# A change to a kernel

A Trainium2 kernel in raw Bass for eight cores. Each change is traced through the code before it is run; then its result is given, and at the end why.

## The inputs

From the reference program:

~~~python
kernel_name = 'mk_seq_preln_d1_jaxref_1024_9a1183'
def setup_inputs(seed: int = 0):
    np.random.seed(seed)
    _w = jnp.asarray
    def _L0_attn_setup():
        import jax, jax.numpy as jnp
        import numpy as np
        SCALE = 1024 ** (-0.5)
        key = jax.random.key(seed)
        ks = jax.random.split(key, 5)
        b, s, d = (4, 4096, 1024)
        x = jax.random.normal(ks[0], (b, s, d), dtype=jnp.float32)
        w_std = (2.0 / (d + d)) ** 0.5
        Wq = jax.random.normal(ks[1], (d, d), dtype=jnp.float32) * w_std
        Wk = jax.random.normal(ks[2], (d, d), dtype=jnp.float32) * w_std
        Wv = jax.random.normal(ks[3], (d, d), dtype=jnp.float32) * w_std
        Wr = jax.random.normal(ks[4], (d, d), dtype=jnp.float32) * w_std
        return {'x': x, 'Wq': Wq, 'Wk': Wk, 'Wv': Wv, 'Wr': Wr}
    _L0_attn_in = _L0_attn_setup()
    def _L0_ffn_setup():
        import jax, jax.numpy as jnp
        import numpy as np
        DIM = 1024
        MOE_INTER = 1024
        SHARED_INTER = 1024
        N_EXPERTS = 6
        TOP_K = 2
        ROUTE_SCALE = 1.0
        B, S = (8, 4096)
        STD = 0.02 / np.sqrt(DIM)
        STD_I = 0.02 / np.sqrt(MOE_INTER)
        key = jax.random.key(seed)
        ks = jax.random.split(key, 10)
        inp = {'x': jax.random.normal(ks[0], (B, S, DIM), dtype=jnp.float32), 'gate_w': jax.random.normal(ks[1], (N_EXPERTS, DIM), dtype=jnp.float32) * STD, 'gate_b': jnp.zeros((N_EXPERTS,), dtype=jnp.float32), 'ew1': jax.random.normal(ks[2], (N_EXPERTS, MOE_INTER, DIM), dtype=jnp.float32) * STD, 'ew2': jax.random.normal(ks[3], (N_EXPERTS, DIM, MOE_INTER), dtype=jnp.float32) * STD_I, 'ew3': jax.random.normal(ks[4], (N_EXPERTS, MOE_INTER, DIM), dtype=jnp.float32) * STD, 'fc1': jax.random.normal(ks[5], (SHARED_INTER, DIM), dtype=jnp.float32) * STD, 'fc2': jax.random.normal(ks[6], (SHARED_INTER, DIM), dtype=jnp.float32) * STD, 'fc3': jax.random.normal(ks[7], (DIM, SHARED_INTER), dtype=jnp.float32) * STD_I}
        return inp
    _L0_ffn_in = _L0_ffn_setup()
    _d = {
        "L0_attn_x": _L0_attn_in["x"],
        "L0_attn_Wq": _L0_attn_in["Wq"],
        "L0_attn_Wk": _L0_attn_in["Wk"],
        "L0_attn_Wv": _L0_attn_in["Wv"],
        "L0_attn_Wr": _L0_attn_in["Wr"],
        "L0_ffn_gate_w": _L0_ffn_in["gate_w"],
        "L0_ffn_gate_b": _L0_ffn_in["gate_b"],
        "L0_ffn_ew1": _L0_ffn_in["ew1"],
        "L0_ffn_ew2": _L0_ffn_in["ew2"],
        "L0_ffn_ew3": _L0_ffn_in["ew3"],
        "L0_ffn_fc1": _L0_ffn_in["fc1"],
        "L0_ffn_fc2": _L0_ffn_in["fc2"],
        "L0_ffn_fc3": _L0_ffn_in["fc3"],
    }
    _x0 = _d["L0_attn_x"]
    _d["L0_attn_x"] = jax.random.normal(jax.random.fold_in(jax.random.key(seed), 1), (8, 4096, 1024), dtype=_x0.dtype)
    del _x0
    return _d
~~~

## The kernel

This version passes the check below. Parts that the changes do not touch are left out, as marked.

~~~python
import numpy as np
import ml_dtypes
from contextlib import ExitStack
import concourse.bass as bass
import concourse.mybir as mybir
from concourse.bass_utils import run_bass_kernel_spmd
F32 = mybir.dt.float32
BF16 = mybir.dt.bfloat16
I32 = mybir.dt.int32
U32 = mybir.dt.uint32
AX = mybir.AxisListType.X
OP = mybir.AluOpType
AF = mybir.ActivationFunctionType
DM = 1024
NC_K = DM // 128
NE = 6
S = 4096
NT = S // 128
NSLAB = NT // 4
# ... lines 20 to 27 stand in the diff
C_IOTA = 4
C_REV = C_IOTA + 194
C_EB = C_REV + 6
C_N = C_EB + 6
def build_program():
    nc = bass.Bass("TRN2", target_bir_lowering=False)
    x_in = nc.dram_tensor("x", [S, DM], F32, kind="ExternalInput").ap()
    xt_in = nc.dram_tensor("xt", [NT, 128, DM], F32, kind="ExternalInput").ap()
    wq_in = nc.dram_tensor("wq", [DM, DM], F32, kind="ExternalInput").ap()
    wk_in = nc.dram_tensor("wk", [DM, DM], F32, kind="ExternalInput").ap()
    wvt_in = nc.dram_tensor("wvt", [DM, DM], F32, kind="ExternalInput").ap()
    wr_in = nc.dram_tensor("wr", [DM, DM], F32, kind="ExternalInput").ap()
    gwt_in = nc.dram_tensor("gwt", [DM, 8], F32, kind="ExternalInput").ap()
    gbt_in = nc.dram_tensor("gbt", [128, NE], F32, kind="ExternalInput").ap()
    ew13_in = nc.dram_tensor("ew13", [NE * 128, 2 * NC_K * DM], F32,
                             kind="ExternalInput").ap()
    ew2_in = nc.dram_tensor("ew2", [NE * 128, NC_K * DM], F32,
                            kind="ExternalInput").ap()
    fc_in = [nc.dram_tensor(f"fc{i}t", [DM, DM], F32, kind="ExternalInput").ap()
# ... lines 47 to 52 left out
    out_hbm = nc.dram_tensor("out", [S + 128, DM], F32, kind="ExternalOutput").ap()
    rows_hbm = nc.dram_tensor("ln2_rows", [S + 128, DM], BF16, kind="Internal").ap()
    list_hbm = nc.dram_tensor("tok_list", [128 * LCOL, 2], F32, kind="Internal").ap()
    t13_hbm = nc.dram_tensor("ew13_bf", [NE * 128, 2 * NC_K * DM], BF16,
                             kind="Internal").ap()
    t2_hbm = nc.dram_tensor("ew2_bf", [NE * 128, NC_K * DM], BF16,
                            kind="Internal").ap()
    def wsrc(w):
        return w.rearrange("(c p) f -> p c f", p=128)
    es = ExitStack()
    with es:
        sb = lambda n, shp, dt: es.enter_context(nc.sbuf_tensor(n, shp, dt))
        sem = lambda n: es.enter_context(nc.semaphore(n))
        def overlay(specs):
            st = ExitStack()
            got = [st.enter_context(nc.sbuf_tensor(n, [128, w], dt))
                   for n, w, dt in specs]
            st.close()
            return got
# ... lines 72 to 75 left out
        gbt = sb("gbt_sb", [128, NE], F32)
        gw_bf = sb("gw_bf", [128, NC_K * 8], BF16)
        r32 = sb("r32", [128, NT], F32)
        rstd = sb("rstd", [128, NT], F32)
        cols = sb("cols", [128, 64], F32)
        gkf = sb("gkf", [128, 8], F32)
        rzc_t = [sb("rzc0", [128, 1], BF16), sb("rzc1", [128, 1], BF16)]
        ft0, ft1 = sb("ft0", [128, 72], F32), sb("ft1", [128, 72], F32)
        ft2, ft3 = sb("ft2", [128, 72], F32), sb("ft3", [128, 72], F32)
        widx, tidx = sb("widx", [128, 72], U32), sb("tidx", [128, 72], U32)
        tw, endc = sb("tw", [128, 72], F32), sb("endc", [128, 8], F32)
        nti, ntf = sb("nti", [128, 8], I32), sb("ntf", [128, 8], F32)
# ... lines 88 to 118 stand in the diff
            ("rzb0", 128, BF16), ("rzb1", 128, BF16), ("junk", DM, BF16)])
        hb, s0, s1, *ln2 = overlay(
            [("hb", 9 * 512, BF16), ("silu0", 512, F32), ("silu1", 512, F32)]
            + [(f"ln2_{i}", DM, BF16) for i in range(4)])
        _h, lg, th, pr, ea, eb, oh1, oh2, m4, posi, pay, adr, ohs, cx = overlay([
            ("h_pad", 9 * 512 + 2048, BF16), ("lg", NCOL, F32), ("th", NCOL, F32),
            ("pr", NCOL, F32), ("ea", NCOL, F32), ("eb", NCOL, F32), ("oh1", NCOL, F32),
            ("oh2", NCOL, F32), ("m4", 4 * NT, F32), ("posi", 6 * NT, I32),
            ("pay", 4 * NT, F32), ("adr", 2 * NT, U32), ("ohs", NCOL, BF16),
            ("cx", NCOL + NE, BF16)])
        ht0, ht1, ht2, _h2, sR, g0, g1, g2, gt0, gt1 = overlay([
# ... lines 130 to 132 left out
        es.enter_context(nc.sbuf_tensor("region_w", [128, 11 * DM + 768], BF16))
        fc = [fc0, fc1, fc2]
        p_b, e_b, w_b, rzb = [p0, p1], [e0, e1], [w0, w1], [rzb0, rzb1]
        silu_b = [s0, s1]
        g_b, gt_b, ht_b = [g0, g1, g2], [gt0, gt1, gt2, gt3], [ht0, ht1, ht2]
        hr_b, y_b = [hr0, hr1], [yb0, yb1, yb2]
        w13 = [wA13, wB13, wC13]
        w2 = [wA2, wB2, wC2]
        v8 = lambda w: w[:].rearrange("p (c f) -> p c f", c=NC_K)
        wq_v, wk_v, wp_v, wvt_v, wr_v = v8(wq), v8(wk), v8(wp), v8(wvt), v8(wr)
        fc_v = [v8(w) for w in fc]
        xT_v = xT[:].rearrange("p (i c t) -> p i c t", i=NT, c=NC_K)
# ... lines 145 to 151 left out
        v6 = lambda b: b[:].rearrange("p (q e) -> p q e", e=NE)
# ... lines 153 to 167 left out
        Pm = [es.enter_context(nc.psum_tensor(f"P{i}", [128, DM], F32)) for i in range(3)]
        ph = ExitStack()
        GQ = ph.enter_context(nc.psum_tensor("GQ", [128, DM], F32))
        ph.close()
        ph = ExitStack()
        gkP = ph.enter_context(nc.psum_tensor("gkP", [128, 8], F32))
        ph.close()
        TB = es.enter_context(nc.psum_tensor("TB", [128, DM], BF16))
        pg = es.enter_context(nc.psum_tensor("pg", [128, 512], F32))
        hbank = lambda n: Pm[1 + n // 2][:, (n % 2) * 512:(n % 2 + 1) * 512]
        s_ident, s_tri, s_cst = sem("s_ident"), sem("s_tri"), sem("s_cst")
        s_gbt, s_gw, s_pay = sem("s_gbt"), sem("s_gw"), sem("s_pay")
        s_wq = [sem(f"s_wq{i}") for i in range(4)]
        s_wk, s_wv, s_wr = sem("s_wk"), sem("s_wv"), sem("s_wr")
        s_fc = [sem(f"s_fc{i}") for i in range(3)]
        s_xt = [sem(f"s_xt{i}") for i in range(11)]
        s_x = [sem(f"s_xrow{i}") for i in range(4)]
        s_zst, s_li, s_cv, s_lsc, s_ll = (sem("s_zst"), sem("s_li"), sem("s_cv"),
                                          sem("s_lsc"), sem("s_ll"))
        s_l2 = [sem(f"s_lrow{i}") for i in range(4)]
        s_w13 = [sem(f"s_wone{i}") for i in range(3)]
        s_w2 = [sem(f"s_wtwo{i}") for i in range(3)]
        s_g = [sem(f"s_g{i}") for i in range(3)]
        s_gt = [sem(f"s_gt{i}") for i in range(4)]
        s_ht = [sem(f"s_ht{i}") for i in range(3)]
        s_ys = sem("s_ys")
        s_vself, s_aself, s_gself = sem("s_vself"), sem("s_aself"), sem("s_gself")
        s_ones, s_zero = sem("s_ones"), sem("s_zero")
        s_wqc, s_wkc, s_cmk, s_pf = sem("s_wqc"), sem("s_wkc"), sem("s_cmk"), sem("s_pf")
        s_mv, s_sum, s_nm, s_r32 = sem("s_mv"), sem("s_sum"), sem("s_nm"), sem("s_r32")
        s_nb, s_exp, s_rz, s_rzb = sem("s_nb"), sem("s_exp"), sem("s_rz"), sem("s_rzb")
        s_gqb, s_rzc, s_wk2 = sem("s_gqb"), sem("s_rzc"), sem("s_wk2")
        s_vsum, s_nmv, s_wvc = sem("s_vsum"), sem("s_nmv"), sem("s_wvc")
        s_gkf, s_wrs, s_fe, s_rstd = sem("s_gkf"), sem("s_wrs"), sem("s_fe"), sem("s_rstd")
        s_x1, s_mv2, s_nb2, s_norm = sem("s_x1"), sem("s_mv2"), sem("s_nb2"), sem("s_norm")
        s_evt, s_silu, s_hb, s_ye = sem("s_evt"), sem("s_silu"), sem("s_hb"), sem("s_ye")
        s_lg, s_th, s_oh, s_pos = sem("s_lg"), sem("s_th"), sem("s_oh"), sem("s_pos")
        s_tab, s_sel = sem("s_tab"), sem("s_sel")
        s_rsilu, s_hrow, s_yev = sem("s_rsilu"), sem("s_hrow"), sem("s_yev")
        t_cm, t_q, t_gq, t_k, t_gk = (sem("t_cm"), sem("t_q"), sem("t_gq"), sem("t_k"),
                                      sem("t_gk"))
        t_f, t_r, t_tr, t_g, t_rank, t_cnt = (sem("t_f"), sem("t_r"), sem("t_tr"),
                                              sem("t_g"), sem("t_rank"), sem("t_cnt"))
        t_h1, t_h3, t_y = sem("t_h1"), sem("t_h3"), sem("t_y")
        t_r1, t_r3, t_ry = sem("t_r1"), sem("t_r3"), sem("t_ry")
        CMK_AT = 20
        uq = lambda i: 1 + i if i < CMK_AT else 2 + i
        UCMK = 1 + CMK_AT
        uk = lambda j: NT + 2 + j
# ... lines 217 to 225 stand in the diff
        tile_of = lambda n: FIRST[ORDER[n]] + step_of[n]
        with nc.Block() as block:
            @block.sync
            def _(y):
                y.dma_start(out=cst[:], in_=cst_in).then_inc(s_cst, 16)
                for i in range(4):
                    y.dma_start(out=xr[i][:], in_=x_in[i*128:(i+1)*128, :]
                                ).then_inc(s_x[i], 16)
                y.dma_start(out=ident[:], in_=ident_in).then_inc(s_ident, 16)
                y.dma_start(out=tri[:], in_=tri_in).then_inc(s_tri, 16)
                y.dma_start(out=gbt[:], in_=gbt_in).then_inc(s_gbt, 16)
                for i in range(4, NT):
                    y.wait_ge(s_r32, i - 3)
# ... lines 239 to 241 left out
                y.dma_start(out=out_hbm[S:S + 128, :], in_=zero[:]).then_inc(s_zst, 16)
# ... lines 243 to 245 left out
                            in_=list_in.rearrange("(p n) two -> p (n two)", p=128)
                            ).then_inc(s_li, 16)
                def x_load(n):
                    if n >= NX:
                        y.wait_ge(s_os[n % NX], 16 * (n // NX))
                        y.wait_ge(s_norm, n - NX + 1)
                    y.dma_start(out=xs[n % NX][:], in_=x_in[n*128:(n+1)*128, :]
                                ).then_inc(s_sl[n % NX], 16)
                def row_store(n):
# ... lines 255 to 278 stand in the diff
                        x_load(n + NX - 2)
# ... lines 280 to 293 stand in the diff
                    y.wait_ge(s_hrow, n + 1)
                    if n >= 3:
                        y.wait_ge(t_ry, n - 2)
                    else:
                        y.wait_ge(t_y, 8 * NSLAB)
                    y.dma_start_transpose(out=ht_v[n % 3], in_=hr_b[n % 2][:]
                                          ).then_inc(s_ht[n % 3], 16)
                for s in range(NSLAB):
                    if s == 4:
                        y.wait_ge(s_lsc, 16 * 2 * NT)
                        y.dma_start(
                            out=lst[:],
                            in_=list_hbm.rearrange("(p n) two -> p (n two)", p=128)
                            ).then_inc(s_ll, 16)
# ... lines 308 to 320 stand in the diff
                        g_turn(n + 3)
                    h_turn(n)
            @block.gpsimd
            def _(g):
                g.dma_start(out=gw_v[:, :, 0:8],
                            in_=gwt_in.rearrange("(c p) f -> p c f", p=128)
                            ).then_inc(s_gw, 16)
                for k in range(4):
                    g.dma_start(out=wq_v[:, 2*k:2*k+2, :],
                                in_=wsrc(wq_in)[:, 2*k:2*k+2, :]).then_inc(s_wq[k], 16)
# ... lines 331 to 355 left out
                g.dma_start(out=wk[:], in_=wsrc(wk_in)).then_inc(s_wk, 16)
# ... lines 357 to 359 left out
                for i in range(NT):
# ... lines 361 to 370 left out
                    if CMK_AT < i <= CMK_AT + 8:
                        c = i - CMK_AT - 1
                        g.wait_ge(s_cmk, 1)
                        g.tensor_tensor(out=wk_v[:, c, :], in0=wk_v[:, c, :], in1=cmk[:],
                                        op=OP.subtract).then_inc(s_wkc, 1)
                    if i == 22:
                        g.dma_start(out=wvt[:], in_=wsrc(wvt_in)).then_inc(s_wv, 16)
                    if i == 26:
                        g.dma_start(out=wr[:], in_=wsrc(wr_in)).then_inc(s_wr, 16)
# ... lines 380 to 394 stand in the diff
                        g.wait_ge(t_gk, j - 1)
                    g.tensor_tensor(out=w_b[j % 2][:], in0=p_b[j % 2][:],
                                    in1=e_b[j % 2][:], op=OP.mult).then_inc(s_wk2, 1)
                    c = (j - 6) // 3
                    if (j - 6) % 3 or not 0 <= c < NC_K:
                        continue
                    g.wait_ge(s_vsum, c + 1)
# ... lines 402 to 408 stand in the diff
                    p = n % 3
                    g.wait_ge(s_mv2, n + 1)
                    if n >= 3:
                        g.wait_ge(s_norm, n - 2)
                    k = step(g.tensor_scalar(out=vtmp, in0=mv[p][:, 1:2],
                                             scalar1=1e-5, scalar2=1.0, op0=OP.add,
                                             op1=OP.mult))
                    g.wait_ge(s_gself, k)
                    k = step(g.tensor_tensor(out=r2[p], in0=vtmp, in1=neghalf,
                                             op=OP.pow))
                    g.wait_ge(s_gself, k)
                    g.tensor_scalar(out=nb2[p], in0=mv[p][:, 0:1], scalar1=r2[p],
# ... lines 421 to 437 stand in the diff
                    g.indirect_dma_start(
# ... lines 439 to 444 stand in the diff
                    g.indirect_dma_start(
                        out=w13[k][:], out_offset=None, in_=t13_hbm,
                        in_offset=bass.IndirectOffsetOnAxis(ap=widx[:, i:i+1], axis=0),
                        bounds_check=last_row, oob_is_err=False
                        ).then_inc(s_w13[k], 16)
                def load2(n):
                    k, i = ORDER[n], tile_of(n)
                    g.indirect_dma_start(
                        out=w2[k][:], out_offset=None, in_=t2_hbm,
                        in_offset=bass.IndirectOffsetOnAxis(ap=widx[:, i:i+1], axis=0),
                        bounds_check=last_row, oob_is_err=False
                        ).then_inc(s_w2[k], 16)
                later = lambda n: next((m for m in range(n + 1, NTILE)
                                        if ORDER[m] == ORDER[n]), None)
# ... lines 459 to 461 left out
                    if n >= 3:
                        g.wait_ge(s_gt[(n - 3) % 4], 16 * ((n - 3) // 4 + 1))
                    g.indirect_dma_start(
                        out=g_b[n % 3][:], out_offset=None, in_=rows_hbm,
                        in_offset=bass.IndirectOffsetOnAxis(ap=tidx[:, t:t+1], axis=0)
                        ).then_inc(s_g[n % 3], 16)
                def y_scatter(n):
                    t = tile_of(n)
                    g.wait_ge(s_yev, n + 1)
# ... lines 471 to 478 stand in the diff
                        in_=y_b[n % 3][:], in_offset=None, compute_op=OP.add
# ... lines 480 to 503 stand in the diff
                        g_rows(n + 5)
                    if later(n) is not None:
                        g.wait_ge(t_r3, n + 1)
                        load13(later(n))
                    if n >= 2 and later(n - 2) is not None:
                        g.wait_ge(t_ry, n - 1)
                        load2(later(n - 2))
                    if n >= 3:
                        y_scatter(n - 3)
                for n in range(NTILE - 3, NTILE):
                    y_scatter(n)
                g.wait_ge(s_ys, 16 * NTILE)
            @block.tensor
            def _(t):
# ... lines 518 to 534 left out
                for i in range(NT):
# ... lines 536 to 549 left out
                    for c in range(NC_K):
                        if i == 0:
                            t.wait_ge(s_wqc, c + 1)
                        for h in range(2):
                            ins = t.matmul(Pm[u % 3][:, h*512:(h+1)*512],
                                           xT_v[:, i, c, :],
# ... lines 556 to 571 left out
                for j in range(NT):
                    u = uk(j)
                    t.wait_ge(s_pf, u - 2)
                    for h in range(2):
                        for c in range(NC_K):
                            ins = t.matmul(Pm[u % 3][:, h*512:(h+1)*512],
                                           xT_v[:, j, c, :],
# ... lines 579 to 592 left out
                for c in range(NC_K):
                    t.wait_ge(s_wrs, c + 1)
                    for n in range(4):
# ... lines 596 to 598 left out
                        if c == NC_K - 1:
                            ins.then_inc(t_f, 1)
                for n in range(4, 16):
                    if n >= 6:
                        t.wait_ge(s_fe, n - 5)
# ... lines 604 to 607 left out
                    ins.then_inc(t_f, 1)
                def r_mm(n):
                    if n >= 3:
                        t.wait_ge(s_x1, n - 2)
                    for h in range(2):
                        for c in range(NC_K):
                            if n == 0 and h == 0:
                                t.wait_ge(s_fe, max(12, 2 * c + 2))
                            ins = t.matmul(rbank(n)[:, h*512:(h+1)*512], xT_v[:, n, c, :],
# ... lines 617 to 619 left out
                def turn(n):
                    t.wait_ge(s_norm, n + 1)
# ... lines 622 to 630 left out
                def gate(n):
# ... lines 632 to 634 left out
                    for c in range(NC_K):
                        ins = t.matmul(pg[:, NE*n:NE*n+NE], xT_v[:, n, c, :],
                                       gw_v[:, c, 0:NE],
# ... lines 638 to 643 left out
                    if n >= 3:
                        gate(n - 3)
                def h_mm(s, j):
                    m = 8 * s + j
                    if m == 0:
                        t.wait_ge(s_fc[0], 16)
                        t.wait_ge(s_fc[1], 16)
                    if m < 2:
                        t.wait_ge(s_x1, NT - 2 + m)
                    else:
# ... lines 654 to 660 stand in the diff
                        t.wait_ge(s_hb, m - 1)
# ... lines 662 to 668 stand in the diff
                    t.wait_ge(s_hb, 8 * s + 8)
                    if s == 0:
                        t.wait_ge(s_fc[2], 16)
                        t.wait_ge(s_x1, NT)
                    for k in range(8):
                        tt, h = k // 2, k % 2
                        if 8 * s + k >= 2:
                            t.wait_ge(s_ye, 8 * s + k - 1)
                        for j in range(NC_K):
                            ins = t.matmul(Pm[0][:, h*512:(h+1)*512],
                                           chunk(s, j)[:, tt*128:(tt+1)*128],
                                           fc_v[2][:, j, h*512:(h+1)*512],
                                           start=(j == 0), stop=(j == NC_K - 1))
                        ins.then_inc(t_y, 1)
                def layer1(n):
                    k = ORDER[n]
                    t.wait_ge(s_gt[n % 4], 16 * (n // 4 + 1))
                    t.wait_ge(s_w13[k], 16 * (step_of[n] + 1))
                    for m in range(2):
                        if n == 0:
                            t.wait_ge(s_hb, 8 * NSLAB - 1 + m)
# ... lines 690 to 698 left out
                def layer2(n):
                    k = ORDER[n]
                    t.wait_ge(s_ht[n % 3], 16 * (n // 3 + 1))
                    t.wait_ge(s_w2[k], 16 * (step_of[n] + 1))
                    if n == 0:
                        t.wait_ge(s_ye, 8 * NSLAB)
                    else:
                        t.wait_ge(s_yev, n)
                    for h in range(2):
                        for j in range(NC_K):
                            ins = t.matmul(Pm[0][:, h*512:(h+1)*512],
                                           ht_v[n % 3][:, j, :],
                                           w2_v[k][:, j, h*512:(h+1)*512],
                                           start=(j == 0), stop=(j == NC_K - 1))
                    ins.then_inc(t_ry, 1)
                for s in range(NSLAB):
                    for j in range(NC_K):
# ... lines 716 to 721 left out
                        if s == 1 and j == 1:
                            t.wait_ge(s_oh, 1)
                            t.wait_ge(s_tri, 16)
                            t.matmul(pg[:, 192:384], tri[:], ohs[:], start=True, stop=False)
                            t.matmul(pg[:, 192:384], ones_bf[:], cx[:, 0:NCOL],
                                     start=False, stop=True)
                            t.matmul(pg[:, 384:390], ones_bf[:], cx[:, NCOL:NCOL+NE],
                                     start=True, stop=True).then_inc(t_rank, 1)
                        if s > 0 and j == 0:
                            y_mm(s - 1)
# ... lines 732 to 739 stand in the diff
            @block.vector
            def _(v):
                own = [0]
                def step(ins):
                    own[0] += 1
                    ins.then_inc(s_vself, 1)
                    return own[0]
                def chain(ins):
                    v.wait_ge(s_vself, step(ins))
# ... lines 749 to 754 left out
                def ln1_stats(i):
                    v.wait_ge(s_x[i % 4], 16 * (i // 4 + 1))
                    if i >= 3:
                        v.wait_ge(s_r32, i - 2)
# ... lines 759 to 778 left out
                for i in range(NT):
# ... lines 780 to 786 left out
                    v.wait_ge(s_r32, i + 1)
# ... lines 788 to 837 left out
                for n in range(16):
                    a, h = n // 2, n % 2
                    v.wait_ge(t_f, n + 1)
                    v.tensor_tensor(out=wp_v[:, a, h*512:(h+1)*512],
                                    in0=Pm[(n // 2) % 3][:, h*512:(h+1)*512],
                                    in1=wq_v[:, a, h*512:(h+1)*512], op=OP.add
                                    ).then_inc(s_fe, 1)
                v.wait_ge(s_rstd, 1)
                def x1_stats(n):
                    xb = xs[n % NX]
                    v.wait_ge(s_sl[n % NX], 16 * (n // NX + 1))
                    v.wait_ge(t_r, n + 1)
                    v.scalar_tensor_tensor(out=xb[:], in0=rbank(n)[:],
                                           scalar=rstd[:, n:n+1], in1=xb[:],
                                           op0=OP.mult, op1=OP.add).then_inc(s_x1, 1)
                    v.wait_ge(s_x1, n + 1)
# ... lines 854 to 856 left out
                tiles = lambda ap: ap.unsqueeze(2).to_broadcast([128, NT, NE])
                experts = lambda ap: ap.unsqueeze(1).to_broadcast([128, NT, NE])
                def route_a():
# ... lines 860 to 863 left out
                    v.tensor_tensor(out=v6(lg), in0=pg[:, 0:NCOL].rearrange(
                        "p (q e) -> p q e", e=NE), in1=experts(gbt[:]), op=OP.add
                        ).then_inc(s_lg, 1)
                def first_of(src, top, hot):
# ... lines 868 to 871 left out
                    chain(v.tensor_tensor(out=v6(eb), in0=v6(ea),
                                          in1=experts(cst[:, C_REV:C_REV+NE]),
# ... lines 874 to 877 left out
                def route_b():
                    v.wait_ge(s_th, 1)
                    chain(v.tensor_scalar(out=pr[:], in0=th[:], scalar1=0.5, scalar2=0.5,
                                          op0=OP.mult, op1=OP.add))
                    first_of(pr, 0, oh1)
                def route_c():
                    chain(v.scalar_tensor_tensor(out=pr[:], in0=oh1[:], scalar=-4.0,
                                                 in1=pr[:], op0=OP.mult, op1=OP.add))
                    first_of(pr, NT, oh2)
                def route_d():
                    chain(v.tensor_tensor(out=ea[:], in0=oh1[:], in1=oh2[:], op=OP.add))
                    chain(v.tensor_copy(out=ohs[:], in_=ea[:]))
                    a, b = ea, eb
                    for d in (1, 2, 4, 8, 16):
                        w = NE * d
                        v.tensor_copy(out=b[:, 0:w], in_=a[:, 0:w])
                        chain(v.tensor_tensor(out=b[:, w:NCOL], in0=a[:, w:NCOL],
                                              in1=a[:, 0:NCOL-w], op=OP.add))
                        a, b = b, a
                    chain(v.memset(cx[:, 0:NE], 0.0))
                    v.tensor_copy(out=cx[:, NE:NCOL+NE], in_=a[:]).then_inc(s_oh, 1)
                    chain(v.scalar_tensor_tensor(out=m4[:, 2*NT:3*NT], in0=m4[:, 0:NT],
                                                 scalar=1e-8, in1=m4[:, NT:2*NT],
                                                 op0=OP.add, op1=OP.add))
# ... lines 902 to 907 left out
                def place():
                    v.wait_ge(t_rank, 1)
                    v.wait_ge(s_oh, 1)
                    chain(v.tensor_tensor(out=v6(ea), in0=pg[:, NCOL:2*NCOL].rearrange(
                        "p (q e) -> p q e", e=NE),
                        in1=experts(cst[:, C_EB:C_EB+NE]), op=OP.add))
# ... lines 914 to 923 left out
                    v.scalar_tensor_tensor(out=adr[:], in0=posi[:, 2*NT:4*NT],
                                           scalar=float(LCOL), in1=posi[:, 4*NT:6*NT],
                                           op0=OP.mult, op1=OP.add).then_inc(s_pos, 1)
                iota = lambda n: cst[:, C_IOTA:C_IOTA + n]
                def tables_a():
                    chain(v.tensor_scalar(out=nti[:, 0:6], in0=pg[:, 384:390], scalar1=127.0,
                                          scalar2=None, op0=OP.add))
# ... lines 931 to 934 left out
                    for e in range(1, NE):
                        chain(v.tensor_tensor(out=endc[:, e:e+1], in0=endc[:, e-1:e],
                                              in1=ntf[:, e:e+1], op=OP.add))
                def tables_b():
# ... lines 939 to 943 left out
                    for e in range(1, NE):
                        v.scalar_tensor_tensor(out=ft0[:], in0=iota(72),
                                               scalar=endc[:, e:e+1], in1=ft0[:],
                                               op0=OP.is_ge, op1=OP.add)
# ... lines 948 to 953 left out
                def tables_c():
                    chain(v.scalar_tensor_tensor(out=ft2[:], in0=ft0[:], scalar=float(NT),
                                                 in1=iota(72), op0=OP.mult, op1=OP.add))
# ... lines 957 to 961 left out
                    chain(v.tensor_scalar(out=ft0[:], in0=ft0[:], scalar1=float(NE - 1),
# ... lines 963 to 965 left out
                    for i in FIRST[1:]:
                        v.memset(ft1[:, i:i+1], 1.0)
                    chain(v.tensor_scalar(out=ft3[:], in0=ft0[:], scalar1=128.0,
                                          scalar2=ccol(C_P4096), op0=OP.mult, op1=OP.add))
                    v.scalar_tensor_tensor(out=widx[:], in0=ft1[:], scalar=-4096.0,
                                           in1=ft3[:], op0=OP.mult, op1=OP.add
# ... lines 972 to 984 left out
                                                 op1=OP.mult, accum_out=self_[:, 0:1]))
                    v.tensor_copy(out=tidx[:, i:i+1], in_=self_[:, 0:1]
                                  ).then_inc(s_sel, 1)
                def h_mult(s, j):
                    v.wait_ge(s_silu, 8 * s + j + 1)
                    v.wait_ge(t_h3, 8 * s + j + 1)
                    if 8 * s + j >= 9:
                        v.wait_ge(t_y, 8 * ((8 * s + j - 9) // 8 + 1))
                    v.tensor_tensor(out=chunk(s, j), in0=silu_b[j % 2][:],
# ... lines 994 to 1006 stand in the diff
                    v.wait_ge(t_r3, n + 1)
                    if n >= 2:
                        v.wait_ge(s_ht[(n - 2) % 3], 16 * ((n - 2) // 3 + 1))
                    v.tensor_tensor(out=hr_b[n % 2][:], in0=sR[:], in1=Pm[2][:],
                                    op=OP.mult).then_inc(s_hrow, 1)
                n_sel = [0]
                def next_select(s):
                    if s >= 5:
                        select(n_sel[0])
# ... lines 1016 to 1018 left out
                for s in range(NSLAB):
# ... lines 1020 to 1033 left out
                for k in range(8):
                    y_add(NSLAB - 1, k)
                    next_select(NSLAB - 1)
                for n in range(1, NTILE):
                    hr_mult(n)
                    if n_sel[0] < NTILE:
                        next_select(NSLAB)
            @block.scalar
            def _(s_):
# ... lines 1043 to 1049 left out
                def root(n, src, scale):
                    if n:
                        s_.wait_ge(s_r32, n)
                    chain(s_.activation(out=lnv, in_=src, func=AF.Ln, bias=ccol(C_EPS),
                                        scale=scale))
                    s_.activation(out=r32[:, n:n+1], in_=lnv, func=AF.Exp,
                                  bias=ccol(C_NL32), scale=-0.5).then_inc(s_r32, 1)
# ... lines 1057 to 1115 left out
                def norm(n):
# ... lines 1117 to 1121 left out
                    s_.activation(out=ln2[n % 4][:], in_=xs[n % NX][:], func=AF.Identity,
                                  bias=nb2[p], scale=r2[p]).then_inc(s_norm, 1)
# ... lines 1124 to 1143 left out
                for s in range(NSLAB):
# ... lines 1145 to 1157 left out
                for n in range(NTILE):
# ... lines 1159 to 1161 left out
                    else:
                        s_.wait_ge(s_hb, 8 * NSLAB)
# ... lines 1164 to 1167 left out
                y_scale(NTILE - 2)
                y_scale(NTILE - 1)
# ... lines 1170 to 1175 left out
def make_in_maps(L0_attn_x, L0_attn_Wq, L0_attn_Wk, L0_attn_Wv, L0_attn_Wr,
# ... lines 1177 to 1183 left out
    gbt = np.tile(f32(L0_ffn_gate_b).reshape(1, NE), (128, 1))
    blocked = lambda a: T2(a).reshape(NE, NC_K, 128, DM).transpose(0, 2, 1, 3)
# ... lines 1186 to 1192 left out
    cst[:, C_REV:C_REV + NE] = NE - np.arange(NE)
    cst[:, C_EB:C_EB + NE] = np.arange(NE) * S
# ... lines 1195 to 1199 left out
    shared = {"wq": f32(L0_attn_Wq), "wk": f32(L0_attn_Wk),
              "wvt": T2(L0_attn_Wv), "wr": f32(L0_attn_Wr),
              "gwt": gwt, "gbt": np.ascontiguousarray(gbt),
              "ew13": np.ascontiguousarray(ew13.reshape(NE * 128, 2 * NC_K * DM)),
              "ew2": np.ascontiguousarray(
                  blocked(L0_ffn_ew2).reshape(NE * 128, NC_K * DM)),
# ... lines 1206 to 1221 left out
~~~

## The check

Each version is built for the chip and then run in the instruction-level simulator with its race detector on. The run must end, and the outputs must be finite and agree with the reference within bounds. A version can fail by a data race, a semaphore race, a deadlock, NaN or inf, wrong values, a read of memory that it has not written, or a refusal by the build. The simulator fills memory that was never written with NaN and refuses most reads of bytes that still belong to an earlier tile.

## Change 1, to the kernel above

~~~diff
--- before.py
+++ after.py
@@ -20,8 +20,10 @@
 NTILE = 2 * NT + NE - 1
 NX = 12
 NCOL = NT * NE
-ORDER = [0, 1] * 3 + [0, 1, 2] * 17 + [0, 2] * 6
-FIRST = [0, 26, 46]
+ORDER = [0, 0, 1, 0, 1] + [0, 1, 2] * 20 + [2, 0, 2, 2]
+FIRST = [0, 24, 46]
+SLABS = [5, 6, 7, 4, 3, 2, 1, 0]
+KEPT = 12
 LCOL = NE * NT + 1
 LN32 = float(np.log(32.0))
 C_EPS, C_NL32, C_P4096 = 0, 1, 2
@@ -88,31 +90,32 @@
         selj, self_ = sb("selj", [128, LCOL], F32), sb("self", [128, 2], F32)
         lst = sb("lst", [128, 2 * LCOL], F32)
         xT = overlay([("xT", NT * DM, BF16)])[0]
-        wB13, wB2, yb0, yb1, yb2, hr0, hr1 = overlay([
-            ("wB13", 2 * NC_K * DM, BF16), ("wB2", NC_K * DM, BF16),
+        yb0, yb1, yb2, hr0, hr1, wB13, wB2 = overlay([
             ("yb0", DM, F32), ("yb1", DM, F32), ("yb2", DM, F32),
-            ("hr0", DM, BF16), ("hr1", DM, BF16)])
+            ("hr0", DM, BF16), ("hr1", DM, BF16),
+            ("wB13", 2 * NC_K * DM, BF16), ("wB2", NC_K * DM, BF16)])
         es.enter_context(nc.sbuf_tensor("region_x", [128, NT * DM], BF16))
-        wq, wk = overlay([("wq_sb", NC_K * DM, BF16), ("wk_sb", NC_K * DM, BF16)])
-        fc0, wp = overlay([("fc0", NC_K * DM, BF16), ("wp", NC_K * DM, BF16)])
-        _a, *ys = overlay([("a_pad", NC_K * DM, BF16)]
-                          + [(f"ys{i}", DM, F32) for i in range(4)])
+        wq = overlay([("wq_sb", NC_K * DM, BF16)])[0]
+        xsA = overlay([(f"xs{i}", DM, F32) for i in range(8, NX)])
+        wA2 = overlay([("wA2", NC_K * DM, BF16)])[0]
+        es.enter_context(nc.sbuf_tensor("region_a", [128, NC_K * DM], BF16))
+        wk = overlay([("wk_sb", NC_K * DM, BF16)])[0]
+        wp = overlay([("wp", NC_K * DM, BF16)])[0]
+        ys = overlay([(f"ys{i}", DM, F32) for i in range(4)])
+        gt2, gt3 = overlay([("gt2", DM, BF16), ("gt3", DM, BF16)])
+        es.enter_context(nc.sbuf_tensor("region_b", [128, NC_K * DM], BF16))
+        wvt, wr = overlay([("wvt_sb", NC_K * DM, BF16), ("wr_sb", NC_K * DM, BF16)])
+        fc2, fc1 = overlay([("fc2", NC_K * DM, BF16), ("fc1", NC_K * DM, BF16)])
         wC13 = overlay([("wC13", 2 * NC_K * DM, BF16)])[0]
-        es.enter_context(nc.sbuf_tensor("region_ab", [128, 2 * NC_K * DM], BF16))
-        wvt = overlay([("wvt_sb", NC_K * DM, BF16)])[0]
-        fc2 = overlay([("fc2", NC_K * DM, BF16)])[0]
-        gt2, gt3 = overlay([("gt2", DM, BF16), ("gt3", DM, BF16)])
-        es.enter_context(nc.sbuf_tensor("region_c", [128, NC_K * DM], BF16))
-        wr = overlay([("wr_sb", NC_K * DM, BF16)])[0]
-        fc1 = overlay([("fc1", NC_K * DM, BF16)])[0]
-        wC2 = overlay([("wC2", NC_K * DM, BF16)])[0]
-        es.enter_context(nc.sbuf_tensor("region_d", [128, NC_K * DM], BF16))
+        es.enter_context(nc.sbuf_tensor("region_cd", [128, 2 * NC_K * DM], BF16))
         *xr, cmk, cmq, zero, ones_d = overlay([(f"xr{i}", DM, F32) for i in range(4)] + [
             ("cmk", DM, F32), ("cmq", DM, BF16), ("zero", DM, F32),
             ("ones_d", 128, BF16)])
-        xs = overlay([(f"xs{i}", DM, F32) for i in range(NX)])
-        wA13, wA2 = overlay([("wA13", 2 * NC_K * DM, BF16), ("wA2", NC_K * DM, BF16)])
+        fc0, *xsF = overlay([("fc0", NC_K * DM, BF16)]
+                            + [(f"xs{i}", DM, F32) for i in range(8)])
+        wC2, wA13 = overlay([("wC2", NC_K * DM, BF16), ("wA13", 2 * NC_K * DM, BF16)])
         es.enter_context(nc.sbuf_tensor("region_f", [128, 3 * NC_K * DM], BF16))
+        xs = xsF + xsA
         p0, p1, gqb, e0, e1, w0, w1, rzb0, rzb1, junk = overlay([
             ("p0", DM, F32), ("p1", DM, F32), ("gqb", DM, F32),
             ("e0", DM, BF16), ("e1", DM, BF16), ("w0", DM, BF16), ("w1", DM, BF16),
@@ -217,9 +220,15 @@
         NU = 2 * NT + 2
         xt_sem = lambda i: s_xt[i] if i < 4 else s_xt[3 + i // 4]
         s_sl = [sem(f"s_sl{i}") for i in range(NX)]
-        s_os = [sem(f"s_os{i}") for i in range(NX)]
-        s_yl = [sem(f"s_yl{i}") for i in range(4)]
-        s_of = [sem(f"s_of{i}") for i in range(4)]
+        s_os = [sem(f"s_os{i}") for i in range(NX + 4)]
+        s_yl = [sem(f"s_yl{i}") for i in range(8)]
+        tile_at = [4 * s + t for s in SLABS for t in range(4)]
+        yslot = [tile_at[p] % NX for p in range(KEPT)] + [
+            k for lo in (NX, 8, NX, 8, NX) for k in range(lo, lo + 4)]
+        ybuf = lambda p: (xs + ys)[yslot[p]]
+        x1_stores = lambda k: len(range(k, NT - KEPT, NX)) if k < NX else 0
+        y_stores = lambda k, p: x1_stores(k) + yslot[:p].count(k)
+        loads = lambda p: yslot[KEPT:p].count(yslot[p])
         rbank = lambda n: Pm[(n + 2) % 3]
         chunk = lambda s, j: hb_v[:, (8 * s + j) % 9, :]
         step_of = [ORDER[:n].count(k) for n, k in enumerate(ORDER)]
@@ -255,24 +264,29 @@
                     y.wait_ge(s_norm, n + 1)
                     y.dma_start(out=rows_hbm[n*128:(n+1)*128, :], in_=ln2[n % 4][:]
                                 ).then_inc(s_l2[n % 4], 16)
-                def y_load(i):
+                def y_load(p):
+                    i, k = tile_at[p], yslot[p]
                     y.wait_ge(s_os[i % NX], 16 * (i // NX + 1))
-                    if i >= 4:
-                        y.wait_ge(s_of[i % 4], 16 * (i // 4))
+                    if k in yslot[:p]:
+                        y.wait_ge(s_os[k], 16 * y_stores(k, p))
                     else:
                         y.wait_ge(t_r, NT)
-                    y.dma_start(out=ys[i % 4][:], in_=out_hbm[i*128:(i+1)*128, :]
-                                ).then_inc(s_yl[i % 4], 16)
+                    y.dma_start(out=ybuf(p)[:], in_=out_hbm[i*128:(i+1)*128, :]
+                                ).then_inc(s_yl[k - 8], 16)
                 y.wait_ge(s_zst, 32)
                 y.wait_ge(s_r32, NT)
                 y.wait_ge(s_wqc, NC_K)
                 y.wait_ge(s_wkc, NC_K)
-                for n in range(NX):
+                for n in range(8):
+                    x_load(n)
+                y.wait_ge(s_fe, 16)
+                for n in range(8, NX):
                     x_load(n)
                 for n in range(NT):
-                    y.wait_ge(s_x1, n + 1)
-                    y.dma_start(out=out_hbm[n*128:(n+1)*128, :], in_=xs[n % NX][:]
-                                ).then_inc(s_os[n % NX], 16)
+                    if n < NT - KEPT:
+                        y.wait_ge(s_x1, n + 1)
+                        y.dma_start(out=out_hbm[n*128:(n+1)*128, :], in_=xs[n % NX][:]
+                                    ).then_inc(s_os[n % NX], 16)
                     if n > 0:
                         row_store(n - 1)
                     if n >= 2 and n + NX - 2 < NT:
@@ -280,14 +294,14 @@
                 row_store(NT - 1)
                 y.wait_ge(t_g, NT)
                 y.dma_start(out=pay[:], in_=pay_in).then_inc(s_pay, 16)
-                for i in range(4):
-                    y_load(i)
+                for p in range(KEPT, KEPT + 4):
+                    y_load(p)
                 def g_turn(n):
                     y.wait_ge(s_g[n % 3], 16 * (n // 3 + 1))
                     if n >= 4:
                         y.wait_ge(t_r3, n - 3)
                     elif n >= 2:
-                        y.wait_ge(t_y, 8 * NSLAB)
+                        y.wait_ge(s_os[NX], 16 * y_stores(NX, NT))
                     y.dma_start_transpose(out=gt_v[n % 4], in_=g_b[n % 3][:]
                                           ).then_inc(s_gt[n % 4], 16)
                 def h_turn(n):
@@ -308,13 +322,15 @@
                     if s == NSLAB - 1:
                         g_turn(0)
                         g_turn(1)
-                    for tt in range(4):
-                        i = 4 * s + tt
-                        y.wait_ge(s_ye, 2 * i + 2)
-                        y.dma_start(out=out_hbm[i*128:(i+1)*128, :], in_=ys[tt][:]
-                                    ).then_inc(s_of[tt], 16)
-                        if 4 <= i + 3 < NT:
-                            y_load(i + 3)
+                    for p in range(4 * s, 4 * s + 4):
+                        i, k = tile_at[p], yslot[p]
+                        y.wait_ge(s_ye, 2 * p + 2)
+                        y.dma_start(out=out_hbm[i*128:(i+1)*128, :], in_=ybuf(p)[:]
+                                    ).then_inc(s_os[k], 16)
+                        for m in {3: (16, 17), 5: (18, 19), 17: (20, 21), 18: (22, 23),
+                                  21: (24, 25), 22: (26, 27), 25: (28, 29),
+                                  27: (30, 31)}.get(p, ()):
+                            y_load(m)
                 g_turn(2)
                 for n in range(NTILE):
                     if n + 3 < NTILE:
@@ -380,15 +396,17 @@
                 def copy13(e):
                     g.dma_start(
                         out=t13_hbm[e*128:(e+1)*128, :].rearrange(
-                            "p (k f) -> (p k) f", f=2 * DM),
+                            "p (k f) -> (p k) f", f=DM // 2),
                         in_=ew13_in[e*128:(e+1)*128, :].rearrange(
-                            "p (k f) -> (p k) f", f=2 * DM)).then_inc(s_cv, 16)
+                            "p (k f) -> (p k) f", f=DM // 2)).then_inc(s_cv, 16)
                 def copy2(e):
                     g.dma_start(
                         out=t2_hbm[e*128:(e+1)*128, :].rearrange(
-                            "p (k f) -> (p k) f", f=2 * DM),
+                            "p (k f) -> (p k) f", f=DM // 2),
                         in_=ew2_in[e*128:(e+1)*128, :].rearrange(
-                            "p (k f) -> (p k) f", f=2 * DM)).then_inc(s_cv, 16)
+                            "p (k f) -> (p k) f", f=DM // 2)).then_inc(s_cv, 16)
+                g.wait_ge(s_r32, NT)
+                g.dma_start(out=fc[0][:], in_=wsrc(fc_in[0])).then_inc(s_fc[0], 16)
                 for j in range(NT):
                     g.wait_ge(s_exp, NT + j + 1)
                     if j >= 2:
@@ -402,7 +420,7 @@
                     g.tensor_scalar(out=nm[c % 3], in0=sm[c % 3], scalar1=-1.0 / DM,
                                     scalar2=1.0, op0=OP.mult, op1=OP.mult
                                     ).then_inc(s_nmv, 1)
-                    if c < 4:
+                    if c < 3:
                         copy13(c)
                 g.memset(neghalf, -0.5).then_inc(s_nmv, 1)
                 def ln2_scale(n):
@@ -421,17 +439,13 @@
                                     scalar2=-1.0, op0=OP.mult, op1=OP.mult
                                     ).then_inc(s_nb2, 1)
                 g.wait_ge(s_nmv, NC_K + 1)
-                g.wait_ge(t_f, 16)
-                g.dma_start(out=fc[1][:], in_=wsrc(fc_in[1])).then_inc(s_fc[1], 16)
-                g.wait_ge(s_fe, 16)
-                g.dma_start(out=fc[0][:], in_=wsrc(fc_in[0])).then_inc(s_fc[0], 16)
-                g.dma_start(out=fc[2][:], in_=wsrc(fc_in[2])).then_inc(s_fc[2], 16)
                 for n in range(NT):
                     ln2_scale(n)
-                copy13(4)
-                copy13(5)
-                for e in range(NE):
-                    copy2(e)
+                    if n == 3:
+                        g.dma_start(out=fc[1][:], in_=wsrc(fc_in[1])).then_inc(s_fc[1], 16)
+                    if n == 14:
+                        g.dma_start(out=fc[2][:], in_=wsrc(fc_in[2])).then_inc(s_fc[2], 16)
+                copy13(3)
                 g.wait_ge(s_pos, 1)
                 g.wait_ge(s_li, 16)
                 for c in range(2 * NT):
@@ -439,6 +453,13 @@
                         out=list_hbm, out_offset=bass.IndirectOffsetOnAxis(
                             ap=adr[:, c:c+1], axis=0),
                         in_=pay_v[:, c, :], in_offset=None).then_inc(s_lsc, 16)
+                    if c in (11, 31):
+                        copy13(4 + c // 31)
+                    if c in (47, 63):
+                        copy2(c // 63)
+                for e in range(2, NE):
+                    g.wait_ge(s_cv, 16 * (NE + e))
+                    copy2(e)
                 last_row = g.to_reg(NE * 128 - 1)
                 def load13(n):
                     k, i = ORDER[n], tile_of(n)
@@ -471,8 +492,8 @@
                     if n > 0:
                         g.wait_ge(s_ys, 16 * n)
                     else:
-                        for k in range(4):
-                            g.wait_ge(s_of[k], 16 * NSLAB)
+                        for k in range(NX + 4):
+                            g.wait_ge(s_os[k], 16 * y_stores(k, NT))
                     g.indirect_dma_start(
                         out=out_hbm, out_offset=bass.IndirectOffsetOnAxis(
                             ap=tidx[:, t:t+1], axis=0),
@@ -480,24 +501,24 @@
                         ).then_inc(s_ys, 16)
                 g.wait_ge(s_cv, 16 * 2 * NE)
                 g.wait_ge(s_tab, 1)
-                g.wait_ge(s_norm, NT)
-                for k in range(NX):
-                    g.wait_ge(s_os[k], 16 * len(range(k, NT, NX)))
+                for k in range(8):
+                    g.wait_ge(s_os[k], 16 * y_stores(k, NT))
                 load13(0)
-                load2(0)
                 for p in range(4):
                     g.wait_ge(s_l2[p], 16 * (NT // 4))
                 for n in range(3):
                     g_rows(n)
                 g.wait_ge(t_h3, 48)
-                load13(1)
-                load2(1)
+                load13(ORDER.index(1))
+                load2(ORDER.index(1))
+                for k in range(8, NX):
+                    g.wait_ge(s_os[k], 16 * y_stores(k, NT))
+                load2(0)
                 for n in range(3, 5):
                     g_rows(n)
                 g.wait_ge(t_h3, 8 * NSLAB)
                 load2(ORDER.index(2))
-                for k in range(4):
-                    g.wait_ge(s_of[k], 16 * NSLAB)
+                g.wait_ge(t_y, 8 * NSLAB)
                 load13(ORDER.index(2))
                 for n in range(NTILE):
                     if n + 5 < NTILE:
@@ -654,7 +675,7 @@
                         t.wait_ge(s_silu, m - 1)
                     for c in range(NC_K):
                         ins = t.matmul(hbank(2 * (j % 2)), fc_v[0][:, c, j*128:(j+1)*128],
-                                       xT_v[:, 4*s:4*s+4, c, :],
+                                       xT_v[:, 4*SLABS[s]:4*SLABS[s]+4, c, :],
                                        start=(c == 0), stop=(c == NC_K - 1))
                     ins.then_inc(t_h1, 1)
                     if m >= 2:
@@ -662,7 +683,7 @@
                     for c in range(NC_K):
                         ins = t.matmul(hbank(2 * (j % 2) + 1),
                                        fc_v[1][:, c, j*128:(j+1)*128],
-                                       xT_v[:, 4*s:4*s+4, c, :],
+                                       xT_v[:, 4*SLABS[s]:4*SLABS[s]+4, c, :],
                                        start=(c == 0), stop=(c == NC_K - 1))
                     ins.then_inc(t_h3, 1)
                 def y_mm(s):
@@ -732,8 +753,10 @@
                 layer1(0)
                 y_mm(NSLAB - 1)
                 for n in range(1, NTILE):
+                    if n == NTILE - 1:
+                        layer2(n - 2)
                     layer1(n)
-                    if n >= 2:
+                    if 2 <= n < NTILE - 1:
                         layer2(n - 2)
                 layer2(NTILE - 2)
                 layer2(NTILE - 1)
@@ -994,13 +1017,13 @@
                                     in1=hbank(2 * (j % 2) + 1), op=OP.mult
                                     ).then_inc(s_hb, 1)
                 def y_add(s, k):
-                    tt, h = k // 2, k % 2
-                    if h == 0:
-                        v.wait_ge(s_yl[tt], 16 * (s + 1))
+                    p, h = 4 * s + k // 2, k % 2
+                    if h == 0 and p >= KEPT:
+                        v.wait_ge(s_yl[yslot[p] - 8], 16 * (loads(p) + 1))
                     v.wait_ge(t_y, 8 * s + k + 1)
-                    v.tensor_tensor(out=ys[tt][:, h*512:(h+1)*512],
+                    v.tensor_tensor(out=ybuf(p)[:, h*512:(h+1)*512],
                                     in0=Pm[0][:, h*512:(h+1)*512],
-                                    in1=ys[tt][:, h*512:(h+1)*512], op=OP.add
+                                    in1=ybuf(p)[:, h*512:(h+1)*512], op=OP.add
                                     ).then_inc(s_ye, 1)
                 def hr_mult(n):
                     v.wait_ge(s_rsilu, n + 1)
~~~

### Trace

1. Hunks in order.
   - Constants: `ORDER` and `FIRST` are new; `SLABS` and `KEPT` are added.
   - SBUF: regions a, b, cd, f and x are re-laid (xs split into `xsF` and `xsA`; fc0 moves to f).
   - Semaphores: `s_os` grows to 16 and `s_yl` to 8; `s_of` goes; slot helpers arrive.
   - Sync: x1 is stored only for n < 20; y_load and y stores run by position p; `g_turn` waits on `s_os[NX]`.
   - GpSimd: weight copies use shorter rows and a new pacing; fc loads move; waits before the weight gathers change.
   - Tensor: `h_mm` reads slab `SLABS[s]`; `layer2(NTILE-3)` moves ahead of the last `layer1`.
   - Vector: `y_add` works on `ybuf(p)`.

2. Lengths. NTILE = 2*32+6-1 = 69 and `ORDER` has 5+60+4 = 69 entries. Buffer 0 occurs 3+20+1 = 24 times, buffer 1 occurs 22, buffer 2 occurs 20+3 = 23. `FIRST = [0, 24, 46]` matches those runs.

3. Space.
   - Regions a and b are 16 KiB each and cd is 32, equal to the old ab, c and d.
   - Region f is 48 KiB: fc0 16 plus eight xs of 4 KiB, or wC2 16 plus wA13 32.
   - Region x: yb 12, hr 4, wB13 32, wB2 16 make 64 KiB. Nothing grows there.

4. Do the new overlays clobber live data?
   - fc0 covers xr0 to xr3 and is loaded after `g.wait_ge(s_r32, NT)`, the wait that already guarded this region.
   - xsA covers wq, whose last printed reader is the `s_fe` add; sync waits `s_fe, 16` before `x_load(8)`.
   - fc1 and fc2 cover wr and wvt; they follow `ln2_scale(3)` and `ln2_scale(14)`, so s_mv2 is at least 4, which needs t_r, and those matmuls follow the t_f ones. The Trainium skill states that matmuls complete in program order.
   - gt2 and gt3 are 4 KiB, exactly ys0; `g_turn` waits for all 3 stores of slot 12. These close.

5. Region x against the new slab order. A tile is 2 KiB of xT, so yb and hr cover tiles 0-7, wB13 tiles 8-23, wB2 tiles 24-31. `t_h3 >= 48` means slabs 5,6,7,4,3,2 are finished, tiles 8 to 31. The loads into wB13 and wB2 are therefore behind their readers. yb and hr are used only after layer 1, behind slabs 1 and 0.

6. Position slots.
   - p 0-11 hold tiles 20-31 in slots 8-11, 0-7; p 12-15 use 12-15; then 8-11, 12-15, 8-11, 12-15.
   - Slot 8 gets x1 store of tile 8, then y stores p 0, 16, 24: total 4, as `y_stores(8, NT)` gives.
   - `y_load(16)` waits 16*2, tile 8 plus p=0. `y_load(24)` waits 48 and is issued at p=21. `y_load(30)` at p=27 waits for slot 14's p=22.
   - Each load is issued before vector needs it: p=20 at 17, p=28 at 25. Slot increments are ordered by the reload waits, so no wait is met by a partial mix.

7. Could `y_add` write a kept xs tile while ScalarE's `norm` still reads it? `turn(n)` waits `s_norm, n + 1` on TensorE. The turn loop is partly left out, but y_mm(0) is in slab iteration s=1, after it, and `y_add` waits t_y. So s_norm is implied. The removed `s_norm, NT` wait before `load13(0)` is likewise implied by the final `s_os` counts.

8. Weight copies: issued before e=2 are six copy13 and copy2(0), copy2(1), eight in all; `wait s_cv >= 16*(6+2)` is the full total. e=3 waits nine. The last wait, 192, equals twelve. Closed.

9. Start of the expert phase. `load13(0)`, `load13(2)`, `load2(2)`, `load2(0)`, `load2(7)`, `load13(7)` are prologue. `ORDER[1]` is 0 again, so tile 1's weights are load13(1) at n=0 after `t_r3 >= 1`. TensorE does layer1(0), then y_mm(7), which serves the t_y wait, so GpSimd reaches n=0. load2(1) comes at n=2 after t_ry 1; layer2(0) is after layer1(2), whose weights came in the prologue. Starts cleanly.

10. End of the expert phase. The last entries are ORDER[65..68] = 2, 0, 2, 2. Does every tile get both loads? The loop is `for n in range(NTILE):` with `load13(later(n))` at n, and `if n >= 2 and later(n - 2) is not None: ... load2(later(n - 2))`. The layer-1 load for 68 is issued at n=67 after t_r3 68. The layer-2 load for 68 belongs to later(67), which would need n = 69. The loop stops at n = 68, where later(66) is asked: ORDER[66] = 0 has no successor, so nothing is issued.

11. Count it. Buffer 2 is used by tiles 7, 10, ..., 64 (20), 65, 67, 68. The load2 calls are 7 from the prologue, then 10 to 64, then 65 (n=66) and 67 (n=67): 22 calls, s_w2[2] ends at 352. `layer2(68)` has step_of 22 and executes `t.wait_ge(s_w2[k], 16 * (step_of[n] + 1))`, that is 368. After the loop GpSimd prints only the three `y_scatter` calls and the s_ys wait. The old ORDER ended 0, 2, 0, 2, so its last reuse distance was two and n=68 issued load2(68).

12. Does moving `layer2(66)` ahead of `layer1(68)` supply it? It changes when t_ry reaches 67, but issues no DMA. TensorE stops in layer2(68), t_ry stays at 68, s_yev never reaches 69, and `y_scatter(68)` leaves GpSimd waiting as well.

13. Weighing: buffer reuse, semaphore counts and DRAM ordering close on the printed lines, so no earlier race is found. The missing load2(68) stops the run on every schedule. The forecast is a hang at the last expert tile.

Verdict before the run: it deadlocks (chance of passing: 3 in 100).

### Result

The version deadlocked.

~~~text
DeadlockException: Deadlock detected!
simulate(): machine quiescent with 5 timeline(s) still parked — deadlock:
  Core 0: PE is stuck at I-10771 (EventSemaphore, just before kernel.py:730): s_wtwo2 (Sem145) is 352 and must be >= 368. Everything found on this core that adds to it has run; PL I-2328 (DMACopy, kernel.py:473) is the last in program order.
  Core 0: PL is stuck at I-2345 (EventSemaphore, just before kernel.py:497): s_yev (Sem200) is 68 and must be >= 69. ACT I-14546 (Activation, kernel.py:1179) would add 1, but comes 2 instructions after I-14544, where ACT is stuck.
  Core 0: DVE is stuck at I-14557 (EventSemaphore, just after kernel.py:1033): barrier_Pool_Activation_PE_DVE_SP_release (Sem97) is 0 and must be >= 1. PL I-14562 (EventSemaphore) would add 4, but comes 8 instructions after I-2345, where PL is stuck.
  Core 0: ACT is stuck at I-14544 (EventSemaphore, just before kernel.py:1179): t_ry (Sem217) is 68 and must be >= 69. PE I-10788 (Matmult, kernel.py:730) would add 1, but comes 17 instructions after I-10771, where PE is stuck.
  Core 0: SP is stuck at I-14559 (EventSemaphore, just after kernel.py:313): barrier_Pool_Activation_PE_DVE_SP_release (Sem97) is 0 and must be >= 1. PL I-14562 (EventSemaphore) would add 4, but comes 8 instructions after I-2345, where PL is stuck.
~~~

## Trying a fix

Steps 10 and 11 found it: PE stops in `layer2(68)` because `s_wtwo2` is 352, not 368. ACT at `t_ry` 69 and PL at `s_yev` 69 follow from that. `load2(NTILE - 1)` is missing and must follow `t_ry` 68, when tile 67 has released `w2[2]`.

~~~diff
--- before.py
+++ after.py
@@ -532,4 +532,6 @@
                     if n >= 3:
                         y_scatter(n - 3)
+                g.wait_ge(t_ry, NTILE - 1)
+                load2(NTILE - 1)
                 for n in range(NTILE - 3, NTILE):
                     y_scatter(n)
~~~

The added gather is the 23rd on `s_w2[2]`, so the count reaches 368. Its wait for `t_ry` 68 orders it after the last read of the old weights and after PE's wait for 352. `layer2(67)` needs `s_yev` 67, and with three `y_b` buffers that needs no scatter from the tail, so the wait should close no cycle. What remains is wrong values or an ordering fault that the hang hid. Chance of passing: 89 in 100.

The patched version passed the check.

The run confirms that the late load ends the hang and that no later fault stops the check; the patched version was not run on a chip. The patch cures the fault and keeps the whole change. It also orders a little more than the fault asks: `y_scatter(66)`, which itself waits only for `s_yev` 67 and for the earlier scatters on `s_ys`, now also stands behind the wait on `t_ry`. That three `y_b` buffers need no tail scatter rested on left-out ScalarE lines. Giving `ORDER` a tail whose last reuse distances are at least two might serve instead.

## Why change 1 failed

The deciding rule is arithmetic on the code: a wait for 16 times k on a load semaphore can pass only if k loads on it are issued. Here `layer2(68)` waits for 23 loads on `s_w2[2]`, and only 22 are issued. A second-layer reload is issued two trips after the buffer's previous use, so that trip has to lie inside the loop. The old `ORDER` ended 0, 2, 0, 2, and n = 68 still issued the last load. A chip would hang as well: the Trainium skill's hang page lists unsatisfiable semaphore waits as a cause.

The trace in hindsight. The forecast was right. Steps 10 and 11 decided it, and both hold. Step 12 also predicted where ScalarE's and GpSimd's progress would end, as reported.

Some steps lean on lines left out, among them step 4 on the increment of `s_mv2` and the `t_f` matmuls that read wvt and wr, step 5 on the ScalarE lines that write yb, and step 7 on the loop that calls `turn`. The first result settles the hang, not the output values. The new overlays and slot counts were checked by the simulator in the patched version, which shares those lines.

To carry over. When a schedule list is reordered and a loop issues each reload a fixed number of trips after the buffer's previous use, check for the last uses of every buffer that the trip which issues the reload still lies inside the loop, and compare the count of loads with the final wait.
